# A change to a kernel

A Trainium2 kernel in raw Bass for eight cores. Each change is traced through the code before it is run; then its result is given, and at the end why.

## The inputs

From the reference program:

~~~python
kernel_name = 'mk_recurrent_d2_jaxref_r8_1193d6'
~~~

The reference program's inputs, by name, type and shape, before any split over the cores:

~~~text
L0_attn_x: float32 [2, 1024, 128]
L0_attn_wq: float32 [128, 128]
L0_attn_wk: float32 [128, 128]
L0_attn_wv: float32 [128, 128]
L0_attn_wo: float32 [128, 128]
L0_ffn_w_gate: float32 [352, 128]
L0_ffn_w_up: float32 [352, 128]
L0_ffn_w_down: float32 [128, 352]
L1_attn_w_qkvb: float32 [3088, 128]
L1_attn_w_o: float32 [128, 1024]
L1_attn_ln_g: float32 [128]
L1_attn_ln_b: float32 [128]
L1_ffn_Wr: float32 [128, 4]
L1_ffn_br: float32 [4]
L1_ffn_W1: float32 [4, 128, 512]
L1_ffn_b1: float32 [4, 512]
L1_ffn_W2: float32 [4, 512, 128]
L1_ffn_b2: float32 [4, 128]
~~~

## The kernel

This version passes the check below. Parts that the changes do not touch are left out, as marked.

~~~python
import concourse.bass as bass
from concourse import mybir
from contextlib import ExitStack
CORES = 8
P = 128
SEQS, SEQ, D = 2, 1024, 128
BLOCKS = SEQ // P
HALF = SEQ // 2
HB = BLOCKS // 2
CHUNKS = 4
CHUNK_TILES = [[(i, t) for i in (2 * n, 2 * n + 1) for t in range(SEQS)] for n in range(CHUNKS)]
DVE_TILES = (2, 0, 0, 0)
HEADS, DH = 16, 64
HD = HEADS * DH
FF0 = 352
BLK = 16
EXPERTS, FF1, TOPK = 4, 512, 2
FT = FF1 // P
NF = EXPERTS * FT
SMALL = HEADS + EXPERTS
NB = 3 * HD + SMALL
EPS = 1e-5
SCALE0 = float(D) ** -0.5
SCALE1 = float(DH) ** -0.5
def recurrent_d2_kernel(nc, x, w_attn0, w_gate_up, w_down, rope, w_qkvb, w_o, rows, w1, b1, w2, b2, out):
    fp32 = mybir.dt.float32
    ALU = mybir.AluOpType
    ACT = mybir.ActivationFunctionType
    X_AX = mybir.AxisListType.X
    STEP = 2.0 ** 22 - 4.0
    ctx = ExitStack()
    with ctx:
        def sb(name, shape, dt=fp32):
            return ctx.enter_context(nc.sbuf_tensor(name, shape, dt))
        def pb(name, shape):
            return ctx.enter_context(nc.psum_tensor(name, shape, fp32))
        def sem(name):
            return ctx.enter_context(nc.semaphore(name))
        X = sb("X", [P, BLOCKS, SEQS, D])
        XN_ROPE = sb("XN_ROPE", [P, 4 * SEQ])
        XNT = sb("XNT", [P, SEQS, BLOCKS, P])
        KCS = sb("KCS", [P, 2, SEQS, SEQ])
        PRT = sb("PRT", [P, 2, SEQS, SEQ])
        XN = XN_ROPE[:, 0:2 * SEQ].rearrange("p (i t d) -> p i t d", i=BLOCKS, t=SEQS)
        ROPE = XN_ROPE[:, 2 * SEQ:4 * SEQ].rearrange("p (m s) -> p m s", m=2)
        KC, KS = KCS[:, 0, :, :], KCS[:, 1, :, :]
        PR, PT = PRT[:, 0, :, :], PRT[:, 1, :, :]
        WA = sb("WA", [P, 6, D])
        WVO = sb("WVO", [P, D])
        WGU_ALL = sb("WGU", [P, 2 * 3 * D])
        WGU = WGU_ALL[:, :].rearrange("p (n c k) -> p n c k", n=2, c=3)
        WD = sb("WD", [P, FF0])
        WGUT = sb("WGUT", [P, 2, FF0])
        WDT = sb("WDT", [P, 3, D])
        WB = sb("WB", [P, NB])
        W1 = sb("W1", [P, EXPERTS * FF1])
        WO = sb("WO", [P, HD // P, D])
        ROWS = sb("ROWS", [P, 2 * D + EXPERTS])
        B1 = sb("B1", [P, NF])
# ... lines 60 to 71 left out
        QP = sb("QP", [P, 2, 2, SEQS, P])
        QR = sb("QR", [P, 2, SEQS, P])
        xq = sb("xq", [P, SEQS * D])
        xqT = sb("xqT", [P, SEQS, P])
        def quant_buffers(name, width):
            return [sb(f"{name}_{part}", [P, n]) for part, n in
                    (("amax", width // BLK), ("scale", width // BLK), ("twice", width // BLK), ("inv", width // BLK), ("size", width))]
# ... lines 79 to 87 left out
        AT = sb("AT", [P, SEQS, P])
# ... lines 89 to 96 left out
        ve1 = sb("ve1", [P, SEQS])
        rstd1 = sb("rstd1", [P, SEQS])
        x1n = sb("x1n", [P, SEQS, D])
        x1T = sb("x1T", [P, SEQS, P])
        tb = sb("tb", [P, SEQS, HEADS])
        sig = sb("sig", [P, SEQS, HEADS])
        nlg = sb("nlg", [P, SEQS, EXPERTS])
# ... lines 104 to 111 left out
        EX = XN_ROPE[:, :].rearrange("p (n c) -> p n c", n=4)
        F = KCS[:, :, :, :].rearrange("p m t s -> p (m t) s")
        PD = PRT[:, :, :, :].rearrange("p m t s -> p (m t) s")
# ... lines 115 to 118 left out
        nd = sb("nd", [P, 4, HEADS])
        zz = sb("zz", [P, 3, HEADS])
        rz = sb("rz", [P, 3, HEADS])
        cc = sb("cc", [P, 10, HEADS])
        OX = sb("OX", [P, HD])
        OV = WB[:, 0:2 * HD].rearrange("p (t c) -> p t c", t=SEQS)
        OT = XNT
        hT = sb("hT", [P, 8, SEQS * P])
        mo = sb("mo", [P, 2, SEQS, D])
# ... lines 128 to 136 left out
        R0 = pb("R0", [P, 1024])
        R1 = pb("R1", [P, 1024])
        HH = pb("HH", [P, 1024])
        YY = pb("YY", [P, 1024])
        XT_SLOTS = (R0[:, 0:512], R0[:, 512:1024], R1[:, 0:512], R1[:, 512:1024])
        K_SLOTS = (HH[:, 512:1024], YY[:, 0:512], R0[:, 0:512], R0[:, 512:1024])
        S_SLOTS = (R1, HH)
        HQ_SLOTS = (YY[:, 512:1024], R0[:, 512:1024])
        GU_SLOTS = (YY, R0)
        QK_SLOTS = (R1, R0, HH, R1)
        V_SLOTS = (YY, R0)
        DOWN = (YY[:, 0:D], HH[:, 512:512 + D])
        X1T_SLOTS = (R0[:, 0:P], HH[:, 2 * P:3 * P])
        SM = R0[:, 768:768 + SEQS * SMALL].rearrange("p (t c) -> p t c", t=SEQS)
        H = [HH[:, 0:256], HH[:, 512:768], R1[:, 0:256], R1[:, 512:768]] + [HH[:, f % 2 * 512:f % 2 * 512 + 256] for f in range(4, NF)]
        Y = [R1[:, k * 256:(k + 1) * 256] for k in range(EXPERTS)]
        OT_SLOTS = (HH, YY)
        WO_SLOTS = (R0[:, 0:D], R0[:, 512:512 + D])
        x_in = [sem(f"x_in{n}") for n in range(CHUNKS)]
        wgu_in, wd_in, wa_in = sem("wgu_in"), sem("wd_in"), sem("wa_in")
        rope_in = [sem(f"rope_in{h}") for h in range(2)]
        wb_in, w1_in, b1_in, w2_in = sem("wb_in"), sem("w1_in"), sem("b1_in"), sem("w2_in")
        wo_in, b2_in, rows_in = sem("wo_in"), sem("b2_in"), sem("rows_in")
        ident_zeroed, const_ready = sem("ident_zeroed"), sem("const_ready")
        dve_step = sem("dve_step")
# ... lines 162 to 176 left out
        gu_done, gate_tanh, h_read, hq_ready = sem("gu_done"), sem("gate_tanh"), sem("h_read"), sem("hq_ready")
        hqT_done, hqT_copied, down_done, down_tanh = sem("hqT_done"), sem("hqT_copied"), sem("down_done"), sem("down_tanh")
        x1_ready, var1_ready, rstd1_ready, x1n_ready = sem("x1_ready"), sem("var1_ready"), sem("rstd1_ready"), sem("x1n_ready")
        x1T_done, x1T_ready = sem("x1T_done"), sem("x1T_ready")
        small_done, beta_tanh, logits_read = sem("small_done"), sem("beta_tanh"), sem("logits_read")
        logits_ready, lexp_ready, gates_ready = sem("logits_ready"), sem("lexp_ready"), sem("gates_ready")
        qk_done, qk_relu, qk_exp, feat_ready = sem("qk_done"), sem("qk_relu"), sem("qk_exp"), sem("feat_ready")
        prod_ready = sem("prod_ready")
        v_done = sem("v_done")
        o0_ready, v1_read, o1_ready = sem("o0_ready"), sem("v1_read"), sem("o1_ready")
        oT_done, oT_copied, wo_done = sem("oT_done"), sem("oT_copied"), sem("wo_done")
        mlp1_done, hT_ready, mlp2_done = sem("mlp1_done"), sem("hT_ready"), sem("mlp2_done")
        gwT_done, gwT_copied, bias_done, bias_copied = sem("gwT_done"), sem("gwT_copied"), sem("bias_done"), sem("bias_copied")
# ... lines 190 to 192 left out
        block = ctx.enter_context(nc.Block())
        def by_head(ap):
            return ap.rearrange("p (h d) -> p h d", d=DH)
        def by_seq(ap):
            return ap.rearrange("p (t k) -> p t k", t=SEQS)
        def flat(ap):
            return ap.rearrange("p t d -> p (t d)")
        @block.sync
        def _(sp):
            for n in (0, 2):
                sp.dma_start(X[:, 2 * n:2 * n + 2, :, :], x[:, 2 * n:2 * n + 2, :, :]).then_inc(x_in[n], 16)
            sp.dma_start(WGU_ALL[:, :].rearrange("p (n c k) -> p n c k", n=2, c=3), w_gate_up).then_inc(wgu_in, 16)
            sp.dma_start(ROPE[:, :, 0:HALF], rope[:, :, 0:HALF]).then_inc(rope_in[0], 16)
            sp.dma_start(WD[:, :], w_down).then_inc(wd_in, 16)
            sp.dma_start(WB[:, :], w_qkvb).then_inc(wb_in, 16)
            sp.dma_start(W1[:, :].rearrange("p (e f) -> p e f", e=EXPERTS), w1.rearrange("e d f -> d e f")).then_inc(w1_in, 16)
            sp.dma_start(ROWS[:, :], rows).then_inc(rows_in, 16)
            sp.dma_start(B1[:, :], b1).then_inc(b1_in, 16)
            sp.dma_start(B2[:, :], b2).then_inc(b2_in, 16)
            sp.dma_start(W2[:, :, :], w2.rearrange("e (c p) d -> p (e c) d", p=P)).then_inc(w2_in, 16)
            sp.dma_start(WO[:, :, :], w_o).then_inc(wo_in, 16)
            for t in range(SEQS):
                sp.wait_ge(out_ready, t + 1)
                sp.dma_start(out[:, t, :], OUT[:, t, :]).then_inc(out_sent, 16)
            sp.wait_ge(out_sent, 16 * SEQS)
        @block.gpsimd
        def _(pool):
# ... lines 220 to 229 left out
            def chunk_rstd(n):
                cols = slice(4 * n, 4 * n + 4)
                pool.wait_ge(var_ready, n + 1)
                gp.tensor_tensor(rstd[:, cols], ve[:, cols], minus_half[:, :], ALU.pow).then_inc(rstd_ready, 1)
            for n in range(CHUNKS):
                chunk_rstd(n)
            pool.wait_ge(q_prod, 1)
            gp.tensor_tensor(QR[:, 0, :, :], QP[:, 0, 0, :, :], QP[:, 0, 1, :, :], ALU.add).then_inc(qr_ready, 1)
            pool.wait_ge(q_prod, 3)
            gp.tensor_tensor(QR[:, 1, :, :], QP[:, 1, 0, :, :], QP[:, 1, 1, :, :], ALU.subtract).then_inc(qr_ready, 1)
            for t in range(SEQS):
                pool.wait_ge(var1_ready, t + 1)
                gp.tensor_tensor(rstd1[:, t:t + 1], ve1[:, t:t + 1], minus_half[:, 0:1], ALU.pow).then_inc(rstd1_ready, 1)
            def product(n, f0, f1):
                pool.wait_ge(feat_ready, max(f0, f1) + 1)
                gp.tensor_tensor(PD[:, n, :], F[:, f0, :], F[:, f1, :], ALU.mult).then_inc(prod_ready, 1)
            product(0, 0, 1)
            product(1, 1, 2)
            product(3, 1, 3)
            product(2, 2, 3)
            def rstd_out(t):
                pool.wait_ge(var2_ready, t + 1)
                gp.tensor_tensor(rstd2[:, t:t + 1], ve2[:, t:t + 1], minus_half[:, 0:1], ALU.pow).then_inc(rstd2_ready, 1)
            for t in range(SEQS):
                rstd_out(t)
        @block.scalar
        def _(act):
# ... lines 257 to 263 left out
            def normalise(n):
                act.wait_ge(nmr_ready, n + 1)
                for i, t in CHUNK_TILES[n][DVE_TILES[n]:]:
                    col = 2 * i + t
                    sc.activation(XN[:, i, t, :], X[:, i, t, :], ACT.Identity, bias=nmr[:, col:col + 1],
                                  scale=rstd[:, col:col + 1]).then_inc(xn_act, 1)
            def copy_xnT(n):
                act.wait_ge(xnT_done, n + 1)
                sc.activation(XNT[:, :, 2 * n:2 * n + 2, :], XT_SLOTS[n].rearrange("p (t i k) -> p t i k", t=SEQS, i=2),
                              ACT.Copy).then_inc(xnT_ready, 1)
            def size(q, src, b0, width):
                return sc.activation(q[4][:, b0:b0 + width], src, ACT.Abs, scale=STEP)
            def size_weights():
                act.wait_ge(w_scaled, 1)
                size(q_w, WGU_ALL[:, :], 0, 2 * 3 * D).then_inc(w_sized, 1)
            def size_w_down():
                act.wait_ge(d_scaled, 1)
                size(q_d, WD[:, :], 0, FF0).then_inc(d_sized, 1)
            def size_hidden(t):
                act.wait_ge(h_scaled, t + 1)
                size(q_h, sg[:, t, :], t * FF0, FF0).then_inc(h_sized, 1)
# ... lines 285 to 294 left out
            act.wait_ge(wvo_done, 1)
            sc.activation(WVO[:, :], YY[:, 896:1024], ACT.Copy).then_inc(wvo_ready, 1)
            size_weights()
            act.wait_ge(xqT_done, 1)
            sc.activation(xqT[:, :, :].rearrange("p t k -> p (t k)"), YY[:, 512:768], ACT.Copy).then_inc(xqT_copied, 1)
            def copy_wguT(k, n):
                act.wait_ge(wguT_done, k + 1)
                sc.activation(WGUT[:, n, :], YY[:, n * 512:n * 512 + FF0], ACT.Copy).then_inc(wguT_copied, 1)
            size_w_down()
            copy_wguT(0, 0)
            copy_wguT(1, 1)
            def gate(t):
                act.wait_ge(gu_done, t + 1)
                sc.activation(tg[:, t, :], GU_SLOTS[t][:, 0:FF0], ACT.Tanh, scale=0.5).then_inc(gate_tanh, 1)
            def exp_scores(t, h):
                act.wait_ge(nmax_ready, t + 1)
                sc.activation(PR[:, t, h * HALF:h * HALF + HALF], S_SLOTS[t][:, h * 512:h * 512 + 512], ACT.Exp,
                              bias=nmax[:, t:t + 1], scale=SCALE0, accum_out=rsum[:, t, h:h + 1]).then_inc(p_ready, 1)
            def copy_pT(t):
                act.wait_ge(pT_done, 2 * t + 1)
                sc.activation(PT[:, t, 0:HALF], S_SLOTS[t][:, 0:512], ACT.Copy).then_inc(pT_copied, 1)
            def copy_at(t):
                act.wait_ge(at_done, t + 1)
                sc.activation(AT[:, t, :], S_SLOTS[t][:, 0:P], ACT.Copy).then_inc(at_copied, 1)
            def copy_pT1(t):
                act.wait_ge(pT_done, 2 * t + 2)
                sc.activation(PT[:, t, HALF:SEQ], S_SLOTS[t][:, 512:1024], ACT.Copy).then_inc(pT_copied, 1)
            def copy_hidden(t):
                act.wait_ge(hqT_done, t + 1)
                sc.activation(hqT[:, 0:2, t, :], HQ_SLOTS[t][:, 0:2 * P].rearrange("p (c k) -> p c k", c=2), ACT.Copy).then_inc(hqT_copied, 1)
                sc.activation(hqT[0:96, 2, t, :], HQ_SLOTS[t][0:96, 2 * P:3 * P], ACT.Copy).then_inc(hqT_copied, 1)
            def tanh_down(t):
                act.wait_ge(down_done, t + 1)
                sc.activation(td[:, t, :], DOWN[t], ACT.Tanh, scale=0.5).then_inc(down_tanh, 1)
            def copy_x1T(t):
                act.wait_ge(x1T_done, t + 1)
                sc.activation(x1T[:, t, :], X1T_SLOTS[t], ACT.Copy).then_inc(x1T_ready, 1)
            gate(0)
            exp_scores(0, 0)
            exp_scores(0, 1)
            size_hidden(0)
            gate(1)
            copy_pT(0)
            copy_pT1(0)
            act.wait_ge(wdT_done, 1)
            sc.activation(WDT[:, 0:2, :].rearrange("p c d -> p (c d)"), YY[:, D:3 * D], ACT.Copy).then_inc(wdT_copied, 1)
            sc.activation(WDT[0:96, 2, :], YY[0:96, 3 * D:4 * D], ACT.Copy).then_inc(wdT_copied, 1)
            exp_scores(1, 0)
            exp_scores(1, 1)
# ... lines 344 to 353 left out
            def relu(n):
                act.wait_ge(qk_done, n + 1)
                sc.activation(EX[:, n, :], QK_SLOTS[n][:, :], ACT.Relu, scale=-1.0).then_inc(qk_relu, 1)
            def exp(n):
                act.wait_ge(qk_relu, n + 1)
                sc.activation(EX[:, n, :], EX[:, n, :], ACT.Exp, scale=-1.0).then_inc(qk_exp, 1)
# ... lines 360 to 374 left out
            def copy_oT(t, half):
                act.wait_ge(oT_done, 2 * t + half + 1)
                sc.activation(OT[:, t, 4 * half:4 * half + 4, :].rearrange("p c k -> p (c k)"),
                              OT_SLOTS[t][:, half * 512:half * 512 + 512], ACT.Copy).then_inc(oT_copied, 1)
            for f in range(NF):
                act.wait_ge(mlp1_done, f + 1)
                if f >= 8:
                    act.wait_ge(mlp2_done, f // FT - 1)
                sc.activation(hT[:, f % 8, :], H[f], ACT.Gelu, bias=B1[:, f:f + 1]).then_inc(hT_ready, 1)
            act.wait_ge(gwT_done, 1)
            sc.activation(gwT[:, :, :], by_seq(HH[0:EXPERTS, 0:256]), ACT.Copy).then_inc(gwT_copied, 1)
            act.wait_ge(bias_done, 1)
            sc.activation(mo[:, 1, :, :], by_seq(HH[:, 512:768]), ACT.Copy).then_inc(bias_copied, 1)
            for t in range(SEQS):
                for half in range(2):
                    copy_oT(t, half)
            act.wait_ge(moe_summed, 1)
            sc.activation(tm[:, :, :], mo[:, 1, :, :], ACT.Tanh).then_inc(moe_tanh, 1)
        @block.vector
        def _(dve):
            v = nc.vector
            steps = [0]
            def mark(ins):
                steps[0] += 1
                ins.then_inc(dve_step, 1)
                return steps[0]
            def need(step):
                dve.wait_ge(dve_step, step)
            def link(ins):
                need(mark(ins))
            def blocks(ap):
                return ap.rearrange("p (n k) -> p n k", k=BLK)
            def one_statistic(col):
                return v.bn_stats(st[:, col, :], X[:, col // 2, col % 2, :])
            def statistics(n):
                dve.wait_ge(x_in[n], 16)
                for col in range(4 * n, 4 * n + 4):
                    last = one_statistic(col)
                return mark(last)
            def moments(n, step):
                need(step)
                for col in range(4 * n, 4 * n + 4):
                    last = v.bn_aggr(mv[:, col, :], st[:, col, :])
                link(last)
                v.tensor_scalar(ve[:, 4 * n:4 * n + 4], mv[:, 4 * n:4 * n + 4, 1], EPS, None, ALU.add).then_inc(var_ready, 1)
            def normalise(n):
                dve.wait_ge(rstd_ready, n + 1)
                cols = slice(4 * n, 4 * n + 4)
                v.scalar_tensor_tensor(nmr[:, cols], mv[:, cols, 0], -1.0, rstd[:, cols], ALU.mult, ALU.mult).then_inc(nmr_ready, 1)
                for i, t in CHUNK_TILES[n][:DVE_TILES[n]]:
                    col = 2 * i + t
                    v.tensor_scalar(XN[:, i, t, :], X[:, i, t, :], mv[:, col, 0:1], rstd[:, col:col + 1],
                                    ALU.subtract, ALU.mult).then_inc(xn_dve, 1)
            def block_max(q, src, b):
                return v.tensor_reduce(q[0][:, b], blocks(src), axis=X_AX, op=ALU.max, apply_absolute_value=True)
            def block_scale(q, b):
                return v.tensor_scalar(q[1][:, b], q[0][:, b], 1.0 / 6.0, 1e-12, ALU.mult, ALU.max)
            def block_inverse(q, b):
                return v.reciprocal(q[3][:, b], q[1][:, b])
            def times(q, part, dst, src, b):
                n = b.stop - b.start
                return v.tensor_tensor(blocks(dst), blocks(src), q[part][:, b].unsqueeze(2).broadcast_to([P, n, BLK]), ALU.mult)
            def rounded(q, a, e):
                return v.scalar_tensor_tensor(a, q[4][:, e], 1.5 * STEP, a, ALU.max, ALU.subtract)
# ... lines 439 to 468 left out
            Q = HH[:, 0:512].rearrange("p (m t k) -> p m t k", m=2, t=SEQS)
# ... lines 470 to 477 left out
            def chunk(n):
                return slice(2 * n * P, 2 * n * P + 2 * P)
            def roped(n, table, dst):
                dve.wait_ge(k_done, n + 1)
                dve.wait_ge(rope_in[n // 2], 16)
                return v.tensor_tensor(dst[:, :, chunk(n)], by_seq(K_SLOTS[n]),
                                       ROPE[:, table, chunk(n)].unsqueeze(1).broadcast_to([P, SEQS, 2 * P]), ALU.mult)
            def cosine(n):
                roped(n, 0, KC).then_inc(kc_ready, 1)
            def sine(n):
                roped(n, 1, KS).then_inc(ks_ready, 1)
# ... lines 489 to 526 left out
            def half_max(t, h):
                dve.wait_ge(scores_done, ((1, 3), (2, 4))[t][h])
                return mark(v.tensor_reduce(smax[:, t, h:h + 1], S_SLOTS[t][:, h * 512:h * 512 + 512], axis=X_AX, op=ALU.max))
            def row_max(t, step):
                need(step)
                v.tensor_scalar(nmax[:, t:t + 1], smax[:, t, 0:1], smax[:, t, 1:2], -SCALE0, ALU.max, ALU.mult).then_inc(nmax_ready, 1)
# ... lines 533 to 535 left out
            def silu(t):
                dve.wait_ge(gate_tanh, t + 1)
                return mark(v.scalar_tensor_tensor(sg[:, t, :], tg[:, t, :], 1.0, GU_SLOTS[t][:, 0:FF0], ALU.add, ALU.mult))
            def times_up(t):
                v.tensor_tensor(sg[:, t, :], sg[:, t, :], GU_SLOTS[t][:, 512:512 + FF0], ALU.mult).then_inc(h_read, 1)
            nb = FF0 // BLK
            b, e = [slice(t * nb, t * nb + nb) for t in range(SEQS)], [slice(t * FF0, t * FF0 + FF0) for t in range(SEQS)]
            def half_scales(t):
                ins = v.tensor_scalar(q_h[2][:, b[t]], q_h[0][:, b[t]], 1.0 / 6.0, 2e-12, ALU.mult, ALU.max)
                step = mark(ins)
                v.tensor_scalar(q_h[1][:, b[t]], q_h[0][:, b[t]], 0.5 / 6.0, 1e-12, ALU.mult, ALU.max)
                return step
            def half_inverse(t):
                return v.reciprocal(q_h[3][:, b[t]], q_h[2][:, b[t]])
# ... lines 550 to 584 left out
            def ffn_gated(t):
                dve.wait_ge(down_tanh, t + 1)
                return mark(v.scalar_tensor_tensor(g0[:, t, :], td[:, t, :], 1.0, DOWN[t], ALU.add, ALU.mult))
            def attention_gated(t):
                dve.wait_ge(s_done, t + 1)
                return mark(v.scalar_tensor_tensor(g0[:, t, :], S_SLOTS[t][:, P:2 * P], rinv[:, t:t + 1], g0[:, t, :], ALU.mult, ALU.mult))
            def residual(t):
                v.scalar_tensor_tensor(x1[:, t, :], g0[:, t, :], 0.5, X[:, 0, t, :], ALU.mult, ALU.add).then_inc(x1_ready, 1)
            def variance(t):
                dve.wait_ge(x1_ready, t + 1)
                link(v.bn_stats(st1[:, t, :], x1[:, t, :]))
                link(v.bn_aggr(mv1[:, t, :], st1[:, t, :]))
                v.tensor_scalar(ve1[:, t:t + 1], mv1[:, t, 1:2], EPS, None, ALU.add).then_inc(var1_ready, 1)
            def normalise1(t):
                dve.wait_ge(rstd1_ready, t + 1)
                v.tensor_scalar(x1n[:, t, :], x1[:, t, :], mv1[:, t, 0:1], rstd1[:, t:t + 1], ALU.subtract,
                                ALU.mult).then_inc(x1n_ready, 1)
            k0 = ffn_gated(0)
            need(k0)
            need(kr)
            need(attention_gated(0))
# ... lines 606 to 613 left out
            kr = mark(v.reciprocal(rinv[:, 1:2], rall[:, 1:2]))
            need(k1)
            times(q_h, 1, sg[:, 1, :], sg[:, 1, :], b[1]).then_inc(hq_ready, 1)
            need(ffn_gated(1))
            need(kr)
            need(attention_gated(1))
            residual(1)
            variance(1)
            normalise1(1)
            def features(n):
                dve.wait_ge(qk_exp, n + 1)
                v.scalar_tensor_tensor(F[:, n, :], QK_SLOTS[n][:, :], 0.0, EX[:, n, :], ALU.max, ALU.add).then_inc(feat_ready, 1)
            def sum_features(n):
                dve.wait_ge(feat_ready, n + 1)
                return mark(v.tensor_reduce(fs[:, n, :], by_head(F[:, n, :]), axis=X_AX, op=ALU.add))
            def dot(n, k):
                dve.wait_ge(prod_ready, k)
                return mark(v.tensor_reduce(dots[:, n, :], by_head(PD[:, n, :]), axis=X_AX, op=ALU.add))
            def weigh(dst, values, coef):
                return v.tensor_tensor(by_head(dst), by_head(values),
                                       cc[:, coef, :].unsqueeze(2).broadcast_to([P, HEADS, DH]), ALU.mult)
            features(0)
            s0 = sum_features(0)
            features(1)
            s1 = sum_features(1)
            dve.wait_ge(small_done, 1)
# ... lines 640 to 684 left out
            k3 = mark(v.tensor_tensor(cc[:, 3, :], nd[:, 3, :], rz[:, 1, :], ALU.mult))
            k8 = mark(v.scalar_tensor_tensor(cc[:, 8, :], sig[:, 0, :], SCALE1 / (1 + EPS), rz[:, 2, :], ALU.mult, ALU.mult))
            need(k9)
            k0 = mark(v.tensor_tensor(cc[:, 0, :], cc[:, 9, :], nd[:, 0, :], ALU.mult))
            need(k3)
            k5 = mark(v.tensor_tensor(cc[:, 5, :], cc[:, 4, :], cc[:, 3, :], ALU.mult))
            need(k0)
            dve.wait_ge(v_done, 1)
            weigh(OV[:, 0, :], V_SLOTS[0][:, :], 0).then_inc(o0_ready, 1)
            dve.wait_ge(lexp_ready, 2)
            k = mark(v.scalar_tensor_tensor(wsel[:, :, :], rank[:, :, :], float(TOPK), lexp[:, :, :], ALU.is_lt, ALU.mult))
            need(k5)
# ... lines 697 to 707 left out
            v.scalar_tensor_tensor(gw[:, :, :], wsel[:, :, :], 0.5, wsum[:, :].unsqueeze(2).broadcast_to([P, SEQS, EXPERTS]),
                                   ALU.mult, ALU.mult).then_inc(gates_ready, 1)
            need(k2)
            k = mark(weigh(OX[:, :], V_SLOTS[0][:, :], 2))
            dve.wait_ge(v_done, 2)
            weigh(OV[:, 1, :], V_SLOTS[1][:, :], 1).then_inc(v1_read, 1)
            need(k)
            dve.wait_ge(v1_read, 1)
            for half in range(2):
                cols = slice(half * 512, half * 512 + 512)
                v.tensor_tensor(OV[:, 1, cols], OV[:, 1, cols], OX[:, cols], ALU.add).then_inc(o1_ready, 1)
            def weigh_expert(ex):
                for t in range(SEQS):
                    y = Y[ex][:, t * D:(t + 1) * D]
                    ins = v.scalar_tensor_tensor(mo[:, ex % 2, t, :], y, gw[:, t, ex:ex + 1], mo[:, (ex + 1) % 2, t, :],
                                                 ALU.mult, ALU.add)
                return ins
# ... lines 725 to 732 left out
            def attended(t):
                dve.wait_ge(wo_done, t + 1)
                return mark(v.tensor_tensor(y1[:, t, :], WO_SLOTS[t], x1n[:, t, :], ALU.add))
            def statistic2(t):
                return mark(v.bn_stats(st2[:, t, :], y1[:, t, :]))
            def moments2(t):
                return mark(v.bn_aggr(mv2[:, t, :], st2[:, t, :]))
            def variance2(t):
                v.tensor_scalar(ve2[:, t:t + 1], mv2[:, t, 1:2], EPS, None, ALU.add).then_inc(var2_ready, 1)
            def centred(t):
                return mark(v.scalar_tensor_tensor(yn[:, t, :], y1[:, t, :], mv2[:, t, 0:1], gscale[:, t, :], ALU.subtract, ALU.mult))
            def result(t):
                dve.wait_ge(rstd2_ready, t + 1)
                v.scalar_tensor_tensor(OUT[:, t, :], yn[:, t, :], rstd2[:, t:t + 1], gbias[:, t, :], ALU.mult, ALU.add).then_inc(out_ready, 1)
# ... lines 747 to 771 left out
        def _(pe):
# ... lines 773 to 777 left out
            def transpose_xn(n):
                for tile in range(4):
                    i, t = tile // 2, tile % 2
                    before = sum(DVE_TILES[:n])
                    if tile < DVE_TILES[n]:
                        pe.wait_ge(xn_dve, before + tile + 1)
                    else:
                        pe.wait_ge(xn_act, 4 * n - before + tile - DVE_TILES[n] + 1)
                    last = tr(XT_SLOTS[n][:, (2 * t + i) * P:(2 * t + i + 1) * P], XN[:, 2 * n + i, t, :], ident[:, :])
                last.then_inc(xnT_done, 1)
            def keys(n):
                pe.wait_ge(xnT_ready, n + 1)
                mm(K_SLOTS[n], WA[:, 2, :], XNT[:, :, 2 * n:2 * n + 2, :], start=True, stop=True).then_inc(k_done, 1)
# ... lines 791 to 804 left out
            def transpose_xq():
                pe.wait_ge(wvo_ready, 1)
                pe.wait_ge(xq_ready, 1)
                for t in range(SEQS):
                    last = tr(YY[:, 512 + t * P:512 + (t + 1) * P], xq[:, t * P:(t + 1) * P], ident[:, :])
                last.then_inc(xqT_done, 1)
            def scores(h, t):
                pe.wait_ge(qr_ready, 2)
                pe.wait_ge(kc_ready, 2 * h + 2)
                pe.wait_ge(ks_ready, 2 * h + 2)
                cols = slice(h * HALF, h * HALF + HALF)
                mm(S_SLOTS[t][:, h * 512:h * 512 + 512], QR[:, 0, t, :], KC[:, t, cols], start=True, stop=False)
                mm(S_SLOTS[t][:, h * 512:h * 512 + 512], QR[:, 1, t, :], KS[:, t, cols], start=False, stop=True).then_inc(scores_done, 1)
            def transpose_gate_up(n):
                pe.wait_ge(wgu_quant, 1)
                for c in range(3):
                    w = min(P, FF0 - c * P)
                    last = tr(YY[:, n * 512 + c * P:n * 512 + c * P + w], WGU[0:w, n, c, :], ident[0:w, 0:w])
                last.then_inc(wguT_done, 1)
            def gate_up(t):
                for n in range(2):
                    last = mm(GU_SLOTS[t][:, n * 512:n * 512 + FF0], xqT[:, t, :], WGUT[:, n, :], start=True, stop=True)
                last.then_inc(gu_done, 1)
# ... lines 828 to 838 left out
            def transpose_p(t, h):
                pe.wait_ge(p_ready, 2 * t + h + 1)
                for i in range(HB):
                    last = tr(S_SLOTS[t][:, h * 512 + i * P:h * 512 + (i + 1) * P],
                              PR[:, t, h * HALF + i * P:h * HALF + (i + 1) * P], ident[:, :])
                last.then_inc(pT_done, 1)
            def attend(t):
                for i in range(BLOCKS):
                    if i % HB == 0:
                        pe.wait_ge(pT_copied, 2 * t + i // HB + 1)
                    last = mm(S_SLOTS[t][:, 0:P], XN[:, i, t, :], PT[:, t, i * P:(i + 1) * P], start=i == 0, stop=i == BLOCKS - 1)
                last.then_inc(at_done, 1)
            def attention_out(t):
                pe.wait_ge(at_copied, t + 1)
                mm(S_SLOTS[t][:, P:2 * P], AT[:, t, :], WVO[:, :], start=True, stop=True).then_inc(s_done, 1)
            def transpose_hidden(t):
                pe.wait_ge(hq_ready, t + 1)
                for n in range(3):
                    w = min(P, FF0 - n * P)
                    last = tr(HQ_SLOTS[t][0:w, n * P:(n + 1) * P], sg[:, t, n * P:n * P + w], ident[:, :])
                last.then_inc(hqT_done, 1)
            def down(t):
                pe.wait_ge(hqT_copied, 2 * t + 2)
                for n in range(3):
                    w = min(P, FF0 - n * P)
                    last = mm(DOWN[t], hqT[0:w, n, t, :], WDT[0:w, n, :], start=n == 0, stop=n == 2)
                last.then_inc(down_done, 1)
            def transpose_x1n(t):
                pe.wait_ge(x1n_ready, t + 1)
                tr(X1T_SLOTS[t], x1n[:, t, :], ident[:, :]).then_inc(x1T_done, 1)
            def transpose_w_down():
                pe.wait_ge(wd_quant, 1)
                pe.wait_ge(h_read, 1)
                for c in range(3):
                    w = min(P, FF0 - c * P)
                    last = tr(YY[0:w, (c + 1) * D:(c + 2) * D], WD[:, c * P:c * P + w], ident[:, :])
                last.then_inc(wdT_done, 1)
            def project(t, col, R, m):
                return mm(R[:, m * 512:m * 512 + 512], x1T[:, t, :], WB[:, col + m * 512:col + m * 512 + 512], start=True, stop=True)
            transpose_p(0, 0)
            transpose_p(0, 1)
            transpose_w_down()
# ... lines 881 to 888 left out
            transpose_x1n(0)
            attention_out(1)
            transpose_hidden(1)
            pe.wait_ge(wb_in, 16)
            pe.wait_ge(x1T_ready, 1)
            project(0, 0, QK_SLOTS[0], 0)
            down(1)
            project(0, 0, QK_SLOTS[0], 1).then_inc(qk_done, 1)
            project(0, HD, QK_SLOTS[1], 0)
            project(0, HD, QK_SLOTS[1], 1).then_inc(qk_done, 1)
            def values(t, half):
                return project(t, 2 * HD, V_SLOTS[t], half)
            values(0, 0)
            transpose_x1n(1)
            values(0, 1).then_inc(v_done, 1)
            pe.wait_ge(x1T_ready, 2)
            project(1, 0, QK_SLOTS[2], 0)
            project(1, 0, QK_SLOTS[2], 1).then_inc(qk_done, 1)
            pe.wait_ge(feat_ready, 1)
            project(1, HD, QK_SLOTS[3], 0)
            project(1, HD, QK_SLOTS[3], 1).then_inc(qk_done, 1)
            pe.wait_ge(feat_ready, 2)
            for t in range(SEQS):
                last = mm(SM[:, t, :], x1T[:, t, :], WB[:, 3 * HD:], start=True, stop=True)
            last.then_inc(small_done, 1)
            values(1, 0)
            pe.wait_ge(logits_read, 1)
            values(1, 1).then_inc(v_done, 1)
            def mlp1(f):
                if f < 4:
                    pe.wait_ge(feat_ready, (3, 3, 4, 4)[f])
                else:
                    pe.wait_ge(hT_ready, f - 3 if f < 6 else f - 1)
                mm(H[f], W1[:, f * P:(f + 1) * P], x1T[:, :, :].rearrange("p t k -> p (t k)"),
                   start=True, stop=True).then_inc(mlp1_done, 1)
            def mlp2(ex, quarter):
                t, half = quarter // 2, quarter % 2
                y = Y[ex][:, t * D:(t + 1) * D]
                first = ex * FT + half * FT // 2
                for f in range(first, first + FT // 2):
                    pe.wait_ge(hT_ready, max(f + 1, 4))
                    last = mm(y, hT[:, f % 8, t * P:(t + 1) * P], W2[:, f, :], start=f == ex * FT, stop=f == (ex + 1) * FT - 1)
                if quarter == 3:
                    last.then_inc(mlp2_done, 1)
            def moe(f0, f1):
                for f in range(f0, f1):
                    if f < NF:
                        mlp1(f)
                    if f > FT:
                        mlp2((f - FT - 1) // FT, (f - FT - 1) % FT)
            def transpose_heads(t):
                for n in range(HD // P):
                    if t == 0:
                        pe.wait_ge(o0_ready, 1)
                    else:
                        pe.wait_ge(o1_ready, n // 4 + 1)
                    last = tr(OT_SLOTS[t][:, n * P:(n + 1) * P], OV[:, t, n * P:(n + 1) * P], ident[:, :])
                    if n % 4 == 3:
                        last.then_inc(oT_done, 1)
            def heads_out(t):
                pe.wait_ge(oT_copied, 2 * t + 2)
                for n in range(HD // P):
                    last = mm(WO_SLOTS[t], OT[:, t, n, :], WO[:, n, :], start=n == 0, stop=n == HD // P - 1)
                last.then_inc(wo_done, 1)
            pe.wait_ge(w1_in, 16)
            moe(0, FT + 1)
            pe.wait_ge(w2_in, 16)
            moe(FT + 1, NF)
            pe.wait_ge(gates_ready, 1)
            pe.wait_ge(hT_ready, NF - 1)
            for t in range(SEQS):
                last = tr(HH[0:EXPERTS, t * P:(t + 1) * P], gw[:, t, :], ident[:, :])
            last.then_inc(gwT_done, 1)
            moe(NF, NF + 1)
            pe.wait_ge(gwT_copied, 1)
            pe.wait_ge(b2_in, 16)
            for t in range(SEQS):
                last = mm(HH[:, 512 + t * D:512 + (t + 1) * D], gwT[:, t, :], B2[:, :], start=True, stop=True)
            last.then_inc(bias_done, 1)
            moe(NF + 1, NF + FT + 1)
            pe.wait_ge(bias_copied, 1)
            transpose_heads(0)
            transpose_heads(1)
# ... lines 972 to 975 left out
def kernel(**inputs):
# ... lines 977 to 1001 left out
    for core in range(CORES):
# ... lines 1003 to 1006 left out
    args = [nc.dram_tensor(f"in_{name}", maps[0][f"in_{name}"].shape, mybir.dt.from_np(maps[0][f"in_{name}"].dtype),
                           kind="ExternalInput").ap() for name in order]
    args.append(nc.dram_tensor("out_dram", (P, SEQS, D), mybir.dt.float32, kind="ExternalOutput").ap())
# ... lines 1010 to 1014 left out
~~~

## The check

Each version is built for the chip and then run in the instruction-level simulator with its race detector on. The run must end, and the outputs must be finite and agree with the reference within bounds. A version can fail by a data race, a semaphore race, a deadlock, NaN or inf, wrong values, a read of memory that it has not written, or a refusal by the build. The simulator fills memory that was never written with NaN and refuses most reads of bytes that still belong to an earlier tile.

## Change 1, to the kernel above

~~~diff
--- before.py
+++ after.py
@@ -24,6 +24,7 @@
 SCALE1 = float(DH) ** -0.5
 def recurrent_d2_kernel(nc, x, w_attn0, w_gate_up, w_down, rope, w_qkvb, w_o, rows, w1, b1, w2, b2, out):
     fp32 = mybir.dt.float32
+    f32r = mybir.dt.float32r
     ALU = mybir.AluOpType
     ACT = mybir.ActivationFunctionType
     X_AX = mybir.AxisListType.X
@@ -52,8 +53,12 @@
         WD = sb("WD", [P, FF0])
         WGUT = sb("WGUT", [P, 2, FF0])
         WDT = sb("WDT", [P, 3, D])
-        WB = sb("WB", [P, NB])
-        W1 = sb("W1", [P, EXPERTS * FF1])
+        WB_RAW = sb("WB_RAW", [P, NB])
+        WB = sb("WB", [P, NB], f32r)
+        WB_HIGH = sb("WB_HIGH", [P, NB], f32r)
+        W1_RAW = sb("W1_RAW", [P, EXPERTS * FF1])
+        W1 = sb("W1", [P, EXPERTS * FF1], f32r)
+        W1_HIGH = sb("W1_HIGH", [P, EXPERTS * FF1], f32r)
         WO = sb("WO", [P, HD // P, D])
         ROWS = sb("ROWS", [P, 2 * D + EXPERTS])
         B1 = sb("B1", [P, NF])
@@ -97,7 +102,7 @@
         ve1 = sb("ve1", [P, SEQS])
         rstd1 = sb("rstd1", [P, SEQS])
         x1n = sb("x1n", [P, SEQS, D])
-        x1T = sb("x1T", [P, SEQS, P])
+        x1T = sb("x1T", [P, 3, SEQS, P], f32r)
         tb = sb("tb", [P, SEQS, HEADS])
         sig = sb("sig", [P, SEQS, HEADS])
         nlg = sb("nlg", [P, SEQS, EXPERTS])
@@ -120,8 +125,8 @@
         zz = sb("zz", [P, 3, HEADS])
         rz = sb("rz", [P, 3, HEADS])
         cc = sb("cc", [P, 10, HEADS])
-        OX = sb("OX", [P, HD])
-        OV = WB[:, 0:2 * HD].rearrange("p (t c) -> p t c", t=SEQS)
+        OX = W1_RAW[:, 0:HD]
+        OV = WB_RAW[:, 0:2 * HD].rearrange("p (t c) -> p t c", t=SEQS)
         OT = XNT
         hT = sb("hT", [P, 8, SEQS * P])
         mo = sb("mo", [P, 2, SEQS, D])
@@ -155,6 +160,8 @@
         x_in = [sem(f"x_in{n}") for n in range(CHUNKS)]
         wgu_in, wd_in, wa_in = sem("wgu_in"), sem("wd_in"), sem("wa_in")
         rope_in = [sem(f"rope_in{h}") for h in range(2)]
+        high_ready = sem("high_ready")
+        low_summed, low_ready = ([sem(f"{name}{n}") for n in range(4)] for name in ("low_summed", "low_ready"))
         wb_in, w1_in, b1_in, w2_in = sem("wb_in"), sem("w1_in"), sem("b1_in"), sem("w2_in")
         wo_in, b2_in, rows_in = sem("wo_in"), sem("b2_in"), sem("rows_in")
         ident_zeroed, const_ready = sem("ident_zeroed"), sem("const_ready")
@@ -177,7 +184,7 @@
         gu_done, gate_tanh, h_read, hq_ready = sem("gu_done"), sem("gate_tanh"), sem("h_read"), sem("hq_ready")
         hqT_done, hqT_copied, down_done, down_tanh = sem("hqT_done"), sem("hqT_copied"), sem("down_done"), sem("down_tanh")
         x1_ready, var1_ready, rstd1_ready, x1n_ready = sem("x1_ready"), sem("var1_ready"), sem("rstd1_ready"), sem("x1n_ready")
-        x1T_done, x1T_ready = sem("x1T_done"), sem("x1T_ready")
+        x1T_done, x1T_high, x1T_low = sem("x1T_done"), sem("x1T_high"), sem("x1T_low")
         small_done, beta_tanh, logits_read = sem("small_done"), sem("beta_tanh"), sem("logits_read")
         logits_ready, lexp_ready, gates_ready = sem("logits_ready"), sem("lexp_ready"), sem("gates_ready")
         qk_done, qk_relu, qk_exp, feat_ready = sem("qk_done"), sem("qk_relu"), sem("qk_exp"), sem("feat_ready")
@@ -204,8 +211,8 @@
             sp.dma_start(WGU_ALL[:, :].rearrange("p (n c k) -> p n c k", n=2, c=3), w_gate_up).then_inc(wgu_in, 16)
             sp.dma_start(ROPE[:, :, 0:HALF], rope[:, :, 0:HALF]).then_inc(rope_in[0], 16)
             sp.dma_start(WD[:, :], w_down).then_inc(wd_in, 16)
-            sp.dma_start(WB[:, :], w_qkvb).then_inc(wb_in, 16)
-            sp.dma_start(W1[:, :].rearrange("p (e f) -> p e f", e=EXPERTS), w1.rearrange("e d f -> d e f")).then_inc(w1_in, 16)
+            sp.dma_start(WB_RAW[:, :], w_qkvb).then_inc(wb_in, 16)
+            sp.dma_start(W1_RAW[:, :].rearrange("p (e f) -> p e f", e=EXPERTS), w1.rearrange("e d f -> d e f")).then_inc(w1_in, 16)
             sp.dma_start(ROWS[:, :], rows).then_inc(rows_in, 16)
             sp.dma_start(B1[:, :], b1).then_inc(b1_in, 16)
             sp.dma_start(B2[:, :], b2).then_inc(b2_in, 16)
@@ -237,6 +244,20 @@
             gp.tensor_tensor(QR[:, 0, :, :], QP[:, 0, 0, :, :], QP[:, 0, 1, :, :], ALU.add).then_inc(qr_ready, 1)
             pool.wait_ge(q_prod, 3)
             gp.tensor_tensor(QR[:, 1, :, :], QP[:, 1, 0, :, :], QP[:, 1, 1, :, :], ALU.subtract).then_inc(qr_ready, 1)
+            def add_high(n, RAW, HIGH, c0, c1):
+                pool.wait_ge(high_ready, n + 1)
+                gp.dma_start(out=RAW[:, c0:c1], in_=HIGH[:, c0:c1].bitcast(fp32), accum_op=ALU.add).then_inc(low_summed[n], 16)
+            def low_part(n, W, RAW, c0, c1):
+                pool.wait_ge(low_summed[n], 16)
+                gp.dma_start(out=W[:, c0:c1], in_=RAW[:, c0:c1]).then_inc(low_ready[n], 16)
+            add_high(0, WB_RAW, WB_HIGH, 0, HD)
+            add_high(1, WB_RAW, WB_HIGH, HD, 2 * HD)
+            low_part(0, WB, WB_RAW, 0, HD)
+            add_high(2, WB_RAW, WB_HIGH, 2 * HD, NB)
+            low_part(1, WB, WB_RAW, HD, 2 * HD)
+            add_high(3, W1_RAW, W1_HIGH, 0, EXPERTS * FF1)
+            low_part(2, WB, WB_RAW, 2 * HD, NB)
+            low_part(3, W1, W1_RAW, 0, EXPERTS * FF1)
             for t in range(SEQS):
                 pool.wait_ge(var1_ready, t + 1)
                 gp.tensor_tensor(rstd1[:, t:t + 1], ve1[:, t:t + 1], minus_half[:, 0:1], ALU.pow).then_inc(rstd1_ready, 1)
@@ -300,6 +321,12 @@
             def copy_wguT(k, n):
                 act.wait_ge(wguT_done, k + 1)
                 sc.activation(WGUT[:, n, :], YY[:, n * 512:n * 512 + FF0], ACT.Copy).then_inc(wguT_copied, 1)
+            def high_part(RAW, HIGH, c0, c1):
+                return sc.activation(HIGH[:, c0:c1], RAW[:, c0:c1], ACT.Copy, scale=-1.0)
+            act.wait_ge(wb_in, 16)
+            high_part(WB_RAW, WB_HIGH, 0, HD).then_inc(high_ready, 1)
+            high_part(WB_RAW, WB_HIGH, HD, 2 * HD).then_inc(high_ready, 1)
+            high_part(WB_RAW, WB_HIGH, 2 * HD, NB).then_inc(high_ready, 1)
             size_w_down()
             copy_wguT(0, 0)
             copy_wguT(1, 1)
@@ -328,8 +355,11 @@
                 sc.activation(td[:, t, :], DOWN[t], ACT.Tanh, scale=0.5).then_inc(down_tanh, 1)
             def copy_x1T(t):
                 act.wait_ge(x1T_done, t + 1)
-                sc.activation(x1T[:, t, :], X1T_SLOTS[t], ACT.Copy).then_inc(x1T_ready, 1)
+                sc.activation(x1T[:, 0, t, :], X1T_SLOTS[t], ACT.Copy, scale=-1.0).then_inc(x1T_high, 1)
+                sc.activation(x1T[:, 1, t, :], X1T_SLOTS[t], ACT.Copy).then_inc(x1T_high, 1)
             gate(0)
+            act.wait_ge(w1_in, 16)
+            high_part(W1_RAW, W1_HIGH, 0, EXPERTS * FF1).then_inc(high_ready, 1)
             exp_scores(0, 0)
             exp_scores(0, 1)
             size_hidden(0)
@@ -599,6 +629,9 @@
                 dve.wait_ge(rstd1_ready, t + 1)
                 v.tensor_scalar(x1n[:, t, :], x1[:, t, :], mv1[:, t, 0:1], rstd1[:, t:t + 1], ALU.subtract,
                                 ALU.mult).then_inc(x1n_ready, 1)
+            def low_x1T(t):
+                dve.wait_ge(x1T_high, 2 * t + 2)
+                v.scalar_tensor_tensor(x1T[:, 2, t, :], X1T_SLOTS[t], -1.0, x1T[:, 1, t, :].bitcast(fp32), ALU.mult, ALU.add).then_inc(x1T_low, 1)
             k0 = ffn_gated(0)
             need(k0)
             need(kr)
@@ -614,6 +647,7 @@
             kr = mark(v.reciprocal(rinv[:, 1:2], rall[:, 1:2]))
             need(k1)
             times(q_h, 1, sg[:, 1, :], sg[:, 1, :], b[1]).then_inc(hq_ready, 1)
+            low_x1T(0)
             need(ffn_gated(1))
             need(kr)
             need(attention_gated(1))
@@ -633,6 +667,7 @@
                 return v.tensor_tensor(by_head(dst), by_head(values),
                                        cc[:, coef, :].unsqueeze(2).broadcast_to([P, HEADS, DH]), ALU.mult)
             features(0)
+            low_x1T(1)
             s0 = sum_features(0)
             features(1)
             s1 = sum_features(1)
@@ -708,7 +743,7 @@
             v.scalar_tensor_tensor(gw[:, :, :], wsel[:, :, :], 0.5, wsum[:, :].unsqueeze(2).broadcast_to([P, SEQS, EXPERTS]),
                                    ALU.mult, ALU.mult).then_inc(gates_ready, 1)
             need(k2)
-            k = mark(weigh(OX[:, :], V_SLOTS[0][:, :], 2))
+            k = mark(weigh(OX, V_SLOTS[0][:, :], 2))
             dve.wait_ge(v_done, 2)
             weigh(OV[:, 1, :], V_SLOTS[1][:, :], 1).then_inc(v1_read, 1)
             need(k)
@@ -873,8 +908,21 @@
                     w = min(P, FF0 - c * P)
                     last = tr(YY[0:w, (c + 1) * D:(c + 2) * D], WD[:, c * P:c * P + w], ident[:, :])
                 last.then_inc(wdT_done, 1)
-            def project(t, col, R, m):
-                return mm(R[:, m * 512:m * 512 + 512], x1T[:, t, :], WB[:, col + m * 512:col + m * 512 + 512], start=True, stop=True)
+            def project(t, col, R, m, part):
+                W = WB if part == 1 else WB_HIGH
+                return mm(R[:, m * 512:m * 512 + 512], x1T[:, part, t, :], W[:, col + m * 512:col + m * 512 + 512],
+                          start=part == 0, stop=part == 2)
+            def project_both(t, col, R):
+                for part in range(3):
+                    if part == 2:
+                        pe.wait_ge(x1T_low, t + 1)
+                    for m in range(2):
+                        last = project(t, col, R, m, part)
+                return last
+            def project_half(t, col, R, m):
+                for part in range(3):
+                    last = project(t, col, R, m, part)
+                return last
             transpose_p(0, 0)
             transpose_p(0, 1)
             transpose_w_down()
@@ -889,27 +937,27 @@
             transpose_x1n(0)
             attention_out(1)
             transpose_hidden(1)
-            pe.wait_ge(wb_in, 16)
-            pe.wait_ge(x1T_ready, 1)
-            project(0, 0, QK_SLOTS[0], 0)
+            pe.wait_ge(low_ready[0], 16)
+            pe.wait_ge(x1T_high, 2)
+            project_both(0, 0, QK_SLOTS[0]).then_inc(qk_done, 1)
             down(1)
-            project(0, 0, QK_SLOTS[0], 1).then_inc(qk_done, 1)
-            project(0, HD, QK_SLOTS[1], 0)
-            project(0, HD, QK_SLOTS[1], 1).then_inc(qk_done, 1)
+            pe.wait_ge(low_ready[1], 16)
+            project_both(0, HD, QK_SLOTS[1]).then_inc(qk_done, 1)
             def values(t, half):
-                return project(t, 2 * HD, V_SLOTS[t], half)
+                return project_half(t, 2 * HD, V_SLOTS[t], half)
+            pe.wait_ge(low_ready[2], 16)
             values(0, 0)
             transpose_x1n(1)
             values(0, 1).then_inc(v_done, 1)
-            pe.wait_ge(x1T_ready, 2)
-            project(1, 0, QK_SLOTS[2], 0)
-            project(1, 0, QK_SLOTS[2], 1).then_inc(qk_done, 1)
+            pe.wait_ge(x1T_high, 4)
+            project_both(1, 0, QK_SLOTS[2]).then_inc(qk_done, 1)
             pe.wait_ge(feat_ready, 1)
-            project(1, HD, QK_SLOTS[3], 0)
-            project(1, HD, QK_SLOTS[3], 1).then_inc(qk_done, 1)
+            project_both(1, HD, QK_SLOTS[3]).then_inc(qk_done, 1)
             pe.wait_ge(feat_ready, 2)
             for t in range(SEQS):
-                last = mm(SM[:, t, :], x1T[:, t, :], WB[:, 3 * HD:], start=True, stop=True)
+                for part in range(3):
+                    W = WB if part == 1 else WB_HIGH
+                    last = mm(SM[:, t, :], x1T[:, part, t, :], W[:, 3 * HD:], start=part == 0, stop=part == 2)
             last.then_inc(small_done, 1)
             values(1, 0)
             pe.wait_ge(logits_read, 1)
@@ -919,8 +967,11 @@
                     pe.wait_ge(feat_ready, (3, 3, 4, 4)[f])
                 else:
                     pe.wait_ge(hT_ready, f - 3 if f < 6 else f - 1)
-                mm(H[f], W1[:, f * P:(f + 1) * P], x1T[:, :, :].rearrange("p t k -> p (t k)"),
-                   start=True, stop=True).then_inc(mlp1_done, 1)
+                for part in range(3):
+                    W = W1 if part == 1 else W1_HIGH
+                    last = mm(H[f], W[:, f * P:(f + 1) * P], x1T[:, part, :, :].rearrange("p t k -> p (t k)"),
+                              start=part == 0, stop=part == 2)
+                last.then_inc(mlp1_done, 1)
             def mlp2(ex, quarter):
                 t, half = quarter // 2, quarter % 2
                 y = Y[ex][:, t * D:(t + 1) * D]
@@ -950,7 +1001,7 @@
                 for n in range(HD // P):
                     last = mm(WO_SLOTS[t], OT[:, t, n, :], WO[:, n, :], start=n == 0, stop=n == HD // P - 1)
                 last.then_inc(wo_done, 1)
-            pe.wait_ge(w1_in, 16)
+            pe.wait_ge(low_ready[3], 16)
             moe(0, FT + 1)
             pe.wait_ge(w2_in, 16)
             moe(FT + 1, NF)
~~~

### Trace

1. The hunks, in order:
- `f32r` is named.
- SBUF: `WB` and `W1` become f32r, with new `WB_RAW`, `WB_HIGH`, `W1_RAW` and `W1_HIGH`.
- `x1T` grows to `[P, 3, SEQS, P]` in f32r.
- `OX` becomes `W1_RAW[:, 0:HD]`, and `OV` becomes a view of `WB_RAW`.
- Semaphores: `high_ready`, `low_summed[0..3]` and `low_ready[0..3]` are added; `x1T_high` and `x1T_low` replace `x1T_ready`.
- SP loads the RAW buffers.
- Pool issues four accumulate DMAs and four casting DMAs before its `rstd1` work.
- ACT makes the negated high parts, and `copy_x1T` now makes two copies.
- DVE gains `low_x1T(0)` after the second `hq_ready`, and `low_x1T(1)` after `features(0)`.
- PE: `project`, the small matmul and `mlp1` run three parts; `down(1)` moves behind the first projection; the waits change.

2. Space. NB = 3092, so `WB` plus `WB_HIGH` add 24736 bytes, `W1` plus `W1_HIGH` add 16384, `x1T` adds 2048 and `OX` gives back 4096: a growth of 39072 bytes per partition. Several declarations are left out, so the total cannot be formed. No refusal can be shown from this.

3. Arithmetic. `high_part` has `scale=-1.0`, so HIGH = -Wh. RAW + HIGH = W - Wh = Wl, cast into `WB`/`W1`. `x1T` part 0 is -xh, part 1 is +xh, and part 2 is slot * -1 + xh = -xl. Part 0 gives xh·Wh, part 1 (`W = WB if part == 1`) gives xh·Wl, and part 2 gives xl·Wh. The signs agree, and the dropped term xl·Wl is second order.

4. DMA legality and order. Is an accumulating or casting DMA legal on Pool? The Trainium skill's DMA page ties both accumulate and cast to the GpSimd path, and counts an f32r destination as a cast. `add_high(n)` waits `high_ready >= n + 1`; ACT increments it in the order WB 0, 1, 2, then W1, so the count identifies the chunk. `low_part(n)` waits `low_summed[n] >= 16`, which is one DMA's full increment on its own semaphore. The weight ranges are covered: 0:1024, 1024:2048, 2048:3092 and 0:2048. This closes on `pool.wait_ge(low_summed[n], 16)`.

5. Deadlock. Pool now waits for the W1 high part before `rstd1`. ACT makes it after `gate(0)` and `w1_in`; SP issues that load with no wait in front of it, and Pool's earlier `qr_ready` work comes before the new DMAs. DVE's `low_x1T(0)` waits for `x1T_high >= 2`. PE issues `transpose_x1n(0)` before its first projection, and `hq_ready` 2 is already incremented. `features(0)` needs `qk_done` 1, which needs `x1T_low` 1; that is earlier on DVE. ACT's place for `copy_x1T` is left out, but no cycle shows in the printed lines.

6. Does the first X1T slot live long enough for its new DVE read? `X1T_SLOTS[0]` is `R0[:, 0:P]`, the first bank of R0. After `transpose_x1n(0)`, PE writes `HH[:, 128:256]` in `attention_out(1)`, `R0[:, 512:...]` (the other bank) in `transpose_hidden(1)`, then R1 in `project_both(0, 0, QK_SLOTS[0])`. R0's first bank is next written by `project_both(0, HD, QK_SLOTS[1])`. The R1 projection has already passed `pe.wait_ge(x1T_low, t + 1)` with value 1. DVE's read is therefore finished first, and this slot is safe.

7. Does the second slot get the same protection? `X1T_SLOTS[1]` is `HH[:, 2 * P:3 * P]`, columns 256:384 of HH's first bank. ACT reads it twice, bringing `x1T_high` to 4. DVE reads it once more:
`v.scalar_tensor_tensor(x1T[:, 2, t, :], X1T_SLOTS[t], -1.0, ...)`, after `dve.wait_ge(x1T_high, 4)`.
PE does `pe.wait_ge(x1T_high, 4)` and then `project_both(1, 0, QK_SLOTS[2])`. `QK_SLOTS = (R1, R0, HH, R1)`, so the destination is HH. Its first trip is part 0, m = 0: a write of `HH[:, 0:512]` with `start=True`. That covers columns 256:384.

8. Is anything between them that orders this pair? In `project_both` the wait `if part == 2: pe.wait_ge(x1T_low, t + 1)` sits behind part 0 and part 1 of both halves. Four matmuls are issued before `x1T_low >= 2` is asked for, and m = 0 has written the slot twice by then. PE's waits before the call are `x1T_high` 4 and the older `low_ready` ones; `x1T_low` was only required at 1. On the DVE side, `low_x1T(1)` follows `features(0)`, which waits `qk_exp` 1; that supplies no edge toward PE's HH write. Both engines are released by the same `x1T_high` value. The read and the write share bytes and bank with no order. If PE wins, DVE subtracts a partial projection instead of x, and the two can also meet in one bank, which the Trainium skill's PSUM page calls a collision between engines.

9. In the old code this slot had only ACT's read, and `pe.wait_ge(x1T_ready, 2)` covered it. The added DVE read extends the slot's life beyond what the replacement wait covers.

10. `OV` in `WB_RAW`: DVE writes it after `v_done` 1, which PE reaches after `low_ready[0..2]`, so all DMA reads of those columns are complete.

11. `OX` in `W1_RAW[:, 0:1024]`: DVE writes it with printed waits including `v_done` 1. `low_part(3)` still reads `W1_RAW`. Its completion, `low_ready[3]`, is waited for by PE only before `moe`, after all the values. Pool's `rstd1_ready` proves that the DMA was issued and the accumulate landed, but not that this read finished. In the printed lines nothing orders the `OX` write after it, though lines 697 to 707 are left out. This is a second suspected race, later in the kernel.

12. PSUM accumulation groups. `project_both` alternates m = 0 and m = 1, which lie in different 2 KiB banks, so each `start` clears only its own bank. The small matmuls finish t = 0's three parts before t = 1 starts, so completed columns are not added to again. `down(1)` writes HH's second bank after the R1 projection, with no group open beside it.

13. Weighing: the HH pair of step 8 is met first and is unordered on every schedule, since the missing edge does not depend on timing. The `OX` overlap comes later and is of the same kind. Wrong values could follow from the race, but a race detector watching unordered access should stop at the pair itself. The forecast is a data race on HH columns 256:384, between PE's first `project_both(1, 0, ...)` matmul and DVE's `low_x1T(1)`.

Verdict before the run: it fails with a data race (chance of passing: 4 in 100).

### Result

The version failed with a data race.

~~~text
PsumBankConflict: PSUM bank conflict (core 0): PE WRITE(HH) and the earlier DVE READ(HH) both use PSUM bank 4, partitions 0-31, and nothing orders them: the earlier instruction is DVE instruction #121 and engine PE is only synchronized with DVE instructions through #119.
Prior Instruction I-529 : DVE TensorScalarPtr wait:S[x1T_high]>=4 out=[dt.float32r@x1T_set+640:[[768, 128], [1, 128]]] in=[dt.float32@HH_set+256:[[1024, 128], [1, 128]], -1, dt.float32@x1T_set+384:[[768, 128], [1, 128]]] op0=AluOpType.mult reverse0=False op1=AluOpType.add reverse1=False apply_transpose=False is_tensor_scalar_addr=False is_scalar_tensor_tensor=True is_tensor_tensor_scan=False negate_second_output=False  update:S[x1T_low]++1
Current Instruction I-871 :  PE Matmult wait:S[x1T_high]>=4 out=[dt.float32@HH_set:[[1024, 128], [1, 512]]] in=[dt.float32r@WB_HIGH_set:[[3092, 128], [1, 512]], dt.float32r@x1T_set+128:[[768, 128], [1, 128]]] start_tensor_calc=True stop_tensor_calc=False tile_size=(128, 128) tile_position=(0, 0) 
~~~

## Trying a fix

Step 8 found it: I-529 is `low_x1T(1)` reading HH columns 256:384, and I-871 the first part-0 matmul of `project_both(1, 0, QK_SLOTS[2])`, both released by `x1T_high` 4. PE needs `x1T_low` 2 before that call. Step 11's `OX` write likewise needs `low_ready[3]`.

~~~diff
--- before.py
+++ after.py
@@ -744,4 +744,5 @@
                                    ALU.mult, ALU.mult).then_inc(gates_ready, 1)
             need(k2)
+            dve.wait_ge(low_ready[3], 16)
             k = mark(weigh(OX, V_SLOTS[0][:, :], 2))
             dve.wait_ge(v_done, 2)
@@ -951,4 +952,5 @@
             values(0, 1).then_inc(v_done, 1)
             pe.wait_ge(x1T_high, 4)
+            pe.wait_ge(x1T_low, 2)
             project_both(1, 0, QK_SLOTS[2]).then_inc(qk_done, 1)
             pe.wait_ge(feat_ready, 1)
~~~

PE now overwrites HH only after DVE's read has counted. `qk_done` 1 and the second transpose precede the new wait, and part 2 already needed `x1T_low` 2, so no cycle is added. The `low_ready[3]` DMA is issued before Pool's `rstd1` work, so DVE's wait can be met. What remains is a fault in left-out lines or wrong values from the f32r split; that is the smaller weight. Chance of passing: 86 in 100.

The patched version passed the check.

The run confirms that the two waits together pass the check; neither was run alone, so the `OX` wait is not proven necessary, and the patched version was not run on a chip. The `x1T_low` wait cures the HH fault. It gives up a possible overlap: the four matmuls of parts 0 and 1 can no longer be issued before DVE's read is done. The change's three-part split stays whole.

## Why change 1 failed

The deciding rule, given by the message and the Trainium skill's PSUM page, is that two engines' accesses to one PSUM bank and quadrant must be ordered. In the first kernel ACT alone read the slot, and `pe.wait_ge(x1T_ready, 2)` covered it.

A chip could be harmed too, if the matmul overlaps or precedes the read (not run): that page lists a TensorE write against a VectorE read there as a collision with wrong data, and the matmul overwrites the bytes being read.

The trace in hindsight. The forecast was right. Steps 7 and 8 decided it. Step 7 holds, and so does step 8's finding that nothing orders the pair, but step 8's list of PE's waits is incomplete: it omits, among others, `pe.wait_ge(x1n_ready, t + 1)` at 2 in `transpose_x1n(1)`, which orders only DVE work before the read.

The message settles the pair named in step 13. It leaves open the doubt of step 11 about `OX` against the casting DMA reading `W1_RAW`, since the run stopped earlier. The patched version closes that doubt with `dve.wait_ge(low_ready[3], 16)`; whether the race was there without it was not run and rests partly on left-out lines.

Step 2 left the space total unformed, and the failing run settles it by reaching execution without a refusal. Step 5 rested on the unseen place of `copy_x1T`; the patched version keeps that place and ran to the end, so it does not deadlock.

To carry over. When a change adds a second engine's read of a PSUM slot, check that the next TensorE write into that bank and quadrant is ordered after the new read, by the read's own semaphore or by a chain of waits that includes the read. The order must be there before the first matmul that writes there, not at a later part of the accumulation.
